# A change to a kernel

A Trainium2 kernel in raw Bass. Each change is traced through the code before it is run; then its result is given, and at the end why.

## The inputs

From the reference program:

~~~python
kernel_name = 'mk_xattn_ffn_d1_seqx_r4_383a61'
~~~

The reference program's inputs, by name, type and shape:

~~~text
x: float32 [1, 2048, 256]
ctx_768: float32 [1, 1601, 192]
mask_BxS2_bk0: bool [1, 1601]
L0_xattn_ln_x_g: float32 [192]
L0_xattn_ln_x_b: float32 [192]
L0_xattn_ln_l_g: float32 [256]
L0_xattn_ln_l_b: float32 [256]
L0_xattn_qn_g: float32 [64]
L0_xattn_kn_g: float32 [64]
L0_xattn_Wq: float32 [256, 256]
L0_xattn_Wkv: float32 [512, 192]
L0_xattn_Wlkv: float32 [512, 256]
L0_xattn_Wo: float32 [256, 256]
L0_xattn_bo: float32 [256]
L0_ffn_router_w: float32 [8, 256]
L0_ffn_w13: float32 [8, 256, 1024]
L0_ffn_w2: float32 [8, 512, 256]
~~~

## The kernel

This version passes the check below. Parts that the changes do not touch are left out, as marked.

~~~python
import concourse.bass as bass
from concourse import mybir
from contextlib import ExitStack
F32 = mybir.dt.float32
F32R = mybir.dt.float32r
I32 = mybir.dt.int32
U32 = mybir.dt.uint32
U8 = mybir.dt.uint8
ALU = mybir.AluOpType
ACT = mybir.ActivationFunctionType
AX = mybir.AxisListType.X
P = 128
TOK, DIM = 2048, 256
CTX, CIN = 1601, 192
H, D = 4, 64
E, I = 8, 512
NT = TOK // P
NC = -(-CTX // P)
NK = NC + NT
KEYS = NK * P
# ... lines 21 to 26 stand in the diff
NM = QB * NG
ROWS = 2 * TOK
BLK = P
NBLK = (ROWS - E) // BLK + E
EW = (DIM // P) * 2 * I + (I // P) * DIM
WC = 512
# ... lines 33 to 36 left out
class Step:
    def __init__(self, i, off):
        self.i, self.off = i, off
# ... lines 40 to 43 left out
    def half(self):
# ... lines 45 to 48 left out
    def back(self, k):
        return Step(self.i, self.off - k)
def run_steps(eng, lo, hi, body):
    if (hi - lo) % 2 or hi - lo < 4 or lo < 5:
        body(Step(None, lo))
        if hi - lo > 1:
            run_steps(eng, lo + 1, hi, body)
        return
    with eng.Fori(0, (hi - lo) // 2) as i:
        body(Step(i, lo))
        body(Step(i, lo + 1))
# ... lines 60 to 65 stand in the diff
        return at.enter_context(nc.sbuf_tensor(name, shape, dt))
    def bank(name, n=1, at=stack):
        return at.enter_context(nc.psum_tensor(name, [P, n, 512], F32))
    with stack:
        names = {}
        def sem(name):
            if name not in names:
                names[name] = stack.enter_context(nc.semaphore(name))
            return names[name]
        ident = sb("ident", [P, P])
# ... lines 76 to 84 left out
        pro = ExitStack()
        ctxt = sb("ctxt", [P, NC, CIN], at=pro)
# ... lines 87 to 92 stand in the diff
        hTe = sb("hTe", [P, 2, I // P, P], F32R)
        ysb = sb("ysb", [P, 2, DIM])
# ... lines 95 to 103 stand in the diff
        wc = sb("wc", [P, 2, 2 * DIM], at=t0)
        xT = sb("xT", [P, 2, 2, P], at=t0)
        m_u8 = sb("m_u8", [P, NC], U8, at=t0)
# ... lines 107 to 113 stand in the diff
        ss = sb("ss", [P, 2 * H], at=t0)
# ... lines 115 to 129 stand in the diff
        t1.close()
        top.close()
        t2 = ExitStack()
# ... lines 133 to 135 left out
        ost = sb("ost", [P, 2, DIM], at=t2)
# ... lines 137 to 181 left out
        W = sb("W", [P, E, 2, EW], F32R)
        ph = ExitStack()
        bX = [bank(f"bX{i}", at=ph) for i in range(2)]
        bA = [bank(f"bA{i}", at=ph) for i in range(2)]
        bV = [bank(f"bV{i}", at=ph) for i in range(2)]
        bK = bank("bK", at=ph)
        bSq = bank("bSq", at=ph)
        ph.close()
        bS = [bank(f"bS{i}", 2, at=ph) for i in range(2)]
        bM = bank("bM", 2, at=ph)
        bPV = bank("bPV", at=ph)
        bT = bank("bT", at=ph)
# ... lines 194 to 203 left out
        bH = bank("bH", at=ph)
# ... lines 205 to 223 stand in the diff
                if ch < n13:
                    k, c = divmod(ch * WC, 2 * I)
                    return w13[e, k * P:(k + 1) * P, c:c + WC]
                k = (ch - n13) * WC // DIM
                return w2[e, k * P:(k + WC // DIM) * P, :].rearrange("(k p) n -> p k n", p=P)
            def load(e, ch):
# ... lines 230 to 232 left out
                sp.dma_start(dst, src(e, ch)).then_inc(sem(f"raw{ch % 2}"), 16)
            load(0, 0)
# ... lines 235 to 243 stand in the diff
                    load(e + (ch + 2) // NCH, (ch + 2) % NCH)
            for ch in range(NCH):
# ... lines 246 to 254 stand in the diff
            xt = x.rearrange("(t p) d -> t p d", p=P)
            ot = out[0:TOK, :].rearrange("(t p) d -> t p d", p=P)
            xlt = xln_d.rearrange("(t p) d -> t p d", p=P)
            def load_x(s):
                sp.dma_start(xin[:, s.par, :], xt[s.v, :, :]).then_inc(sem(f"xin{s.par}"), 16)
# ... lines 260 to 288 left out
        def _(pool):
            def held():
                pool.sem_inc(sem("pool_held"), 1)
            pool.memset(ident[:], 0.0).then_inc(sem("id0"), 1)
            pool.memset(ctxt[:, NC - 1, :], 0.0).then_inc(sem("ctx_pad"), 1)
            pool.memset(mcol[:], 0.0).then_inc(sem("mc0"), 1)
            pool.wait_ge(sem("id0"), 1)
# ... lines 296 to 305 stand in the diff
                        pool.wait_ge(sem("kT_mm"), t.v - 1)
                    pool.wait_ge(sem("mcol"), 1)
                    held()
                    pool.tensor_copy(knat[:, t.par, :, D + 1], mcol[:, bass.ds(t.v, 1)].to_broadcast([P, H]))\
                        .then_inc(sem("kmask"), 1)
# ... lines 311 to 327 stand in the diff
                n = NCH * i + ch
                half = NCH // 2 * i + ch // 2
                pool.wait_ge(sem(f"raw{ch % 2}"), 16 * half + 16)
                return n, half
            def split_body(i, ch, first):
                n, half = split(i, ch)
                if not first:
                    pool.wait_ge(sem(f"wst{ch % 2}"), 32 * half)
# ... lines 336 to 349 stand in the diff
            pool.iota(iot_i[:], pattern=[[1, P]], base=0, channel_multiplier=0).then_inc(sem("iota"), 1)
# ... lines 351 to 394 left out
        def _(act):
# ... lines 396 to 405 left out
            act.dma_start(m_u8[:, 0:NC - 1], mask[0:(NC - 1) * P].rearrange("(t p) -> p t", p=P),
# ... lines 407 to 448 stand in the diff
                act.copy(Q1[D:2 * D, par, :], bT[0:D, 0, :]).then_inc(sem("q1h"), 1)
# ... lines 450 to 471 stand in the diff
                    if not (s.i is None and s.off < 2):
# ... lines 473 to 514 left out
        def _(dve):
            link_n = [0]
            def link(ins):
                link_n[0] += 1
# ... lines 519 to 524 stand in the diff
            link(dve.tensor_scalar(mcol[:, 0:NF], m_u8[:, 0:NF], -1.0, BIG, ALU.add, ALU.mult))
            link(dve.memset(mcol[:, NF:NC], -BIG))
            dve.tensor_scalar(mcol[0:CTX - NF * P, NF:NC], m_u8[0:CTX - NF * P, NF:NC], -1.0, BIG, ALU.add, ALU.mult)\
                .then_inc(sem("mcol"), 1)
# ... lines 529 to 558 stand in the diff
                        dve.wait_ge(sem("v_mm"), s.v - 1)
                    for k in range(2):
                        r = P if (k == 0 or a == 'l') else CIN - P
                        g0 = 0 if a == 'c' else 4
# ... lines 563 to 608 stand in the diff
            link(dve.tensor_tensor(va[:, L], rsd[:, L], rsd[:, L], ALU.mult))
            dve.tensor_tensor(va[:, L], va[:, L], mvs[:, L, 1], ALU.mult).then_inc(sem("v2"), 1)
# ... lines 611 to 628 stand in the diff
                dve.tensor_tensor(Q1[0:D, par, :], bT[0:D, 0, :], Q2[0:D, par, :].bitcast(F32), ALU.subtract)\
                    .then_inc(sem("q_lo"), 1)
            def piece(v, k):
                i, g = divmod(k, NG)
                w = min(PIECE, KEYS - g * PIECE)
                dve.wait_ge(sem("m_mm"), NM * v + k + 1)
                if w > 512:
                    src = bM[:, :, :].rearrange("p b c -> p (b c)")[:, 0:w]
                else:
                    src = bM[:, 0, 0:w]
                dve.tensor_reduce(mpart[:, i, g:g + 1], src, AX, ALU.max).then_inc(sem("m_red"), 1)
            def maxima(v):
                dve.wait_ge(sem("m_red"), NM * v + NM)
# ... lines 642 to 678 stand in the diff
                    if not (t.i is None and t.off < 2):
                        dve.wait_ge(sem(f"ox{t.par}"), 16 * t.half)
                        dve.wait_ge(sem(f"ol{t.par}"), 16 * t.half)
# ... lines 682 to 793 left out
            def ffn(s, x_, g, h):
# ... lines 795 to 809 left out
                if h:
                    t = s.back(2)
                    dve.wait_ge(sem("y_e"), t.v + 1)
                    if not (t.i is None and t.off < 2):
                        dve.wait_ge(sem(f"add{t.par}"), 16 * t.half)
                    dve.tensor_scalar(ysb[:, t.par, :], bY[:, 0, 0:DIM], wtab[:, bass.ds(t.v, 1)], None, ALU.mult)\
                        .then_inc(sem("ysb"), 1)
            for lo, hi, a in FFN_SEGMENTS:
                run_steps(dve, lo, hi, lambda s, a=a: ffn(s, *a))
# ... lines 819 to 825 stand in the diff
                        r = P if (k == 0 or a == 'l') else CIN - P
                        last = pe.transpose(bX[s.par][0:r, 0, k * P:(k + 1) * P],
                                            xn[:, s.par, k * P:k * P + r], ident[:])
                    last.then_inc(sem("xT_mm"), 1)
                if b:
# ... lines 831 to 870 stand in the diff
                pe.wait_ge(sem("qst"), v + 1)
                if not isinstance(v, int) or v:
                    pe.wait_ge(sem("c_row"), v)
# ... lines 874 to 880 stand in the diff
                if not (isinstance(v, int) and v == 0 and k == 0):
                    pe.wait_ge(sem("m_red"), NM * v + k)
# ... lines 883 to 950 stand in the diff
                if a:
                    pe.wait_ge(sem("ost"), s.v + 1)
                    for k in range(2):
                        last = pe.transpose(bFT[s.par][:, 0, k * P:(k + 1) * P], ost[:, s.par, k * P:(k + 1) * P],
                                            ident[:])
                    last.then_inc(sem("oT_mm"), 1)
                if b:
# ... lines 958 to 961 left out
                    for k in range(2):
                        last = pe.matmul(bFY[t.par][:, 0, 0:DIM], oT[:, t.par, k, :], wot[:, k, :],
# ... lines 964 to 1003 left out
            def ffn(s, x_, g, h):
# ... lines 1005 to 1025 left out
                if g:
                    for k in range(2):
                        last = three(bU[t.par][:, 0, :], xTe[:, t.par, 0, k, :], xTe[:, t.par, 1, k, :], W, eg,
                                     k * 2 * I + I, I, k == 0, k == 1)
                    last.then_inc(sem("u_mm"), 1)
                if x_:
# ... lines 1032 to 1034 left out
                    for k in range(2):
                        last = pe.transpose(bXe[:, 0, k * P:(k + 1) * P], xg[:, s.par, k * P:(k + 1) * P], ident[:])
                    last.then_inc(sem("xTe_mm"), 1)
                if h:
# ... lines 1039 to 1041 left out
                    for k in range(I // P):
                        last = three(bY[:, 0, 0:DIM], hTe[:, 0, k, :], hTe[:, 1, k, :], W, eh,
                                     2 * 2 * I + k * DIM, DIM, k == 0, k == I // P - 1)
# ... lines 1045 to 1050 stand in the diff
    import numpy as np
# ... lines 1052 to 1071 left out
~~~

## The check

Each version is built for the chip and then run in the instruction-level simulator with its race detector on. The run must end, and the outputs must be finite and agree with the reference within bounds. A version can fail by a data race, a semaphore race, a deadlock, NaN or inf, wrong values, a read of memory that it has not written, or a refusal by the build. The simulator fills memory that was never written with NaN and refuses most reads of bytes that still belong to an earlier tile.

## Change 1, to the kernel above

~~~diff
--- before.py
+++ after.py
@@ -21,6 +21,7 @@
 A = D + 2
 QB = 4
 NB = NT // QB
+VW = 2 * D + 1
 NP = (NK + 1) // 2
 PIECE = 1024
 NG = -(-KEYS // PIECE)
@@ -60,6 +61,7 @@
 def build(nc, x, ctx_in, mask, ln_x_g, ln_x_b, ln_l_g, ln_l_b, qn_g, kn_g, w_lat, w_ctx, wo_t, bo,
           router_t, w13, w2, out):
     xln_d = nc.dram_tensor("xln_d", [TOK, DIM], F32, kind="Internal").ap()
+    v_d = nc.dram_tensor("v_d", [H, P, NK, VW], F32, kind="Internal").ap()
     wsp_d = nc.dram_tensor("wsp_d", [E, P, 2, EW], F32, kind="Internal").ap()
     stack = ExitStack()
     def sb(name, shape, dt=F32, at=stack):
@@ -87,6 +89,8 @@
         knat = sb("knat", [P, 2, H, A], at=pro)
         xn = sb("xn", [P, 2, DIM], at=pro)
         pro.close()
+        Ph = sb("Ph", [P, 2, 2, QB * P], F32R, at=pro)
+        pro.close()
         xg = sb("xg", [P, 2, DIM])
         xTe = sb("xTe", [P, 2, 2, 2, P], F32R)
         hs = sb("hs", [P, I])
@@ -95,9 +99,8 @@
         big = ExitStack()
         S1 = sb("S1", [P, H, KEYS], F32R, at=big)
         S2 = sb("S2", [P, H, KEYS], F32R, at=big)
-        qnat = sb("qnat", [P, NT, H, A], at=big)
+        qnat = sb("qnat", [P, QB + H * NT, A], at=big)
         top = ExitStack()
-        V = sb("V", [P, NK, H, D + 1], at=top)
         t0 = ExitStack()
         xall = sb("xall", [P, NT, DIM], at=t0)
         wl = sb("wl", [P, 2, 3 * DIM], at=t0)
@@ -107,7 +110,7 @@
         gq = sb("gq", [P, 2, D], at=t0)
         gs = sb("gs", [P, D], at=t0)
         mvs = sb("mvs", [P, NK, 2], at=t0)
-        st6 = sb("st6", [P, 2, 6], at=t0)
+        st6 = sb("st6", [P, NK, 6], at=t0)
         rsd = sb("rsd", [P, NK], at=t0)
         sda = sb("sda", [P, NK], at=t0)
         va = sb("va", [P, NK], at=t0)
@@ -115,15 +118,20 @@
         nrm = sb("nrm", [P, 2 * H], at=t0)
         rn0 = sb("rn0", [P, 2 * H], at=t0)
         rn = sb("rn", [P, 2 * H], at=t0)
+        Vs = sb("Vs", [P, 2, H, VW], F32R, at=t0)
         t0.close()
         t1 = ExitStack()
+        V = sb("V", [P, 2, NK, VW], F32R, at=t1)
         Q1 = sb("Q1", [P, 2, QB * P], F32R, at=t1)
         Q2 = sb("Q2", [P, 2, QB * P], F32R, at=t1)
-        PT = sb("PT", [P, 2, 2, QB * P], at=t1)
+        part = ExitStack()
+        PT = sb("PT", [P, 2, 2, QB * P], at=part)
+        part.close()
+        Pl = sb("Pl", [P, 2, 2, QB * P], F32R, at=t1)
         qst = sb("qst", [P, QB, A], at=t1)
         wraw = sb("wraw", [P, 2, WC], at=t1)
         whi = sb("whi", [P, 2, WC], F32R, at=t1)
-        wlo = sb("wlo", [P, 2, WC], F32R, at=t1)
+        oT_a = sb("oT_a", [P, QB * P], at=t1)
         mpart = sb("mpart", [P, QB, NG], at=t1)
         cmax = sb("cmax", [P, QB], at=t1)
         orec = sb("orec", [P, QB], at=t1)
@@ -205,19 +213,33 @@
         bY = bank("bY", at=ph)
         ph.close()
         block = stack.enter_context(nc.Block())
+        q_by_head = qnat[:, QB:, :].rearrange("p (h t) a -> p h t a", t=NT)
         def heads(ap, lo=0, n=D):
             return ap.rearrange("p (h d) -> p h d", h=ap.shape[1] // n)
         @block.sync
         def _(sp):
-            sp.dma_start(ctxt[:, 0:NC - 1, :], ctx_in[0:(NC - 1) * P, :].rearrange("(t p) d -> p t d", p=P))\
-                .then_inc(sem("ctx_in"), 16)
+            for n, (lo, hi) in enumerate(CTX_LOADS):
+                sp.dma_start(ctxt[:, lo:hi, :], ctx_in[lo * P:hi * P, :].rearrange("(t p) d -> p t d", p=P))\
+                    .then_inc(sem(f"ctx_in{n}"), 16)
             sp.wait_ge(sem("ctx_pad"), 1)
             sp.dma_start(ctxt[0:CTX - (NC - 1) * P, NC - 1, :], ctx_in[(NC - 1) * P:CTX, :])\
-                .then_inc(sem("ctx_in2"), 16)
+                .then_inc(sem("ctx_in_l"), 16)
             sp.dma_start(xall[:], x.rearrange("(t p) d -> p t d", p=P)).then_inc(sem("x_in"), 16)
             sp.dma_start(wl[:], w_lat.rearrange("(k p) n -> p k n", p=P)).then_inc(sem("wl_in"), 16)
+            def v_store(s):
+                sp.wait_ge(sem("v_lo"), s.v + 1)
+                sp.dma_start(v_d[:, :, s.v, :].rearrange("h p c -> p h c"), Vs[:, s.par, :, :].bitcast(F32))\
+                    .then_inc(sem(f"v_st{s.par}"), 16)
+            run_steps(sp, 0, NK, v_store)
+            def v_load(h):
+                sp.dma_start(V[:, h % 2, :, :].bitcast(F32), v_d[h]).then_inc(sem(f"v_in{h % 2}"), 16)
+            for j in range(2):
+                sp.wait_ge(sem(f"v_st{j}"), (NK + 1 - j) // 2 * 16)
             sp.wait_ge(sem("klo"), NK)
             sp.wait_ge(sem("s1"), NK)
+            sp.wait_ge(sem("q_s"), NT)
+            v_load(0)
+            v_load(1)
             NCH = EW // WC
             def src(e, ch):
                 n13 = (DIM // P) * 2 * I // WC
@@ -235,9 +257,9 @@
             load(0, 1)
             def store(e, i, ch):
                 sp.wait_ge(sem("wsplit"), NCH * i + ch + 1)
-                for part, buf in enumerate((whi, wlo)):
-                    sp.dma_start(wsp_d[e, :, part, ch * WC:(ch + 1) * WC], buf[:, ch % 2, :].bitcast(F32))\
-                        .then_inc(sem(f"wst{ch % 2}"), 16)
+                for part, buf in enumerate((whi[:, ch % 2, :].bitcast(F32), wraw[:, ch % 2, :])):
+                    sp.dma_start(wsp_d[e, :, part, ch * WC:(ch + 1) * WC], buf).then_inc(sem(f"wst{ch % 2}"), 16)
+                sp.wait_ge(sem(f"wst{ch % 2}"), 32 * (NCH // 2 * i + ch // 2) + 32)
             with sp.Fori(0, E - 1) as e:
                 for ch in range(NCH):
                     store(e, e, ch)
@@ -246,9 +268,10 @@
                 store(E - 1, E - 1, ch)
                 if ch + 2 < NCH:
                     load(E - 1, ch + 2)
-            for j in range(2):
-                sp.wait_ge(sem(f"wst{j}"), E * NCH // 2 * 32)
-            sp.wait_ge(sem("o_ev"), 4 * NB)
+            for h in range(2, H):
+                sp.wait_ge(sem("pv"), 2 + NP * NB * (h - 1))
+                v_load(h)
+            sp.wait_ge(sem("o_ev"), UNITS + 1)
             sp.dma_start(bob[:], bo.partition_broadcast(P)).then_inc(sem("c_bo"), 16)
             sp.dma_start(wot[:], wo_t.rearrange("(k p) n -> p k n", p=P)).then_inc(sem("c_wo"), 16)
             sp.dma_start(rt[:], router_t.rearrange("(k p) n -> p k n", p=P)).then_inc(sem("c_rt"), 16)
@@ -296,10 +319,18 @@
             pool.affine_select(out=ident[:], in_=ident[:], compare_op=ALU.not_equal, fill=1.0, base=0,
                                pattern=[[-1, P]], channel_multiplier=1).then_inc(sem("ident"), 1)
             pool.memset(knat[:, :, :, D:D + 1], -1.0).then_inc(sem("kn0"), 1)
-            pool.memset(qnat[:, :, :, D:D + 1], 0.0).then_inc(sem("qn0"), 1)
-            pool.memset(qnat[:, :, :, D + 1:D + 2], 1.0).then_inc(sem("qn0"), 1)
-            pool.memset(V[:, :, :, D:D + 1], 1.0).then_inc(sem("v1"), 1)
-            def pro(s, mk, qs, s1):
+            pool.memset(Vs[:, :, :, D:D + 1].bitcast(F32), 1.0).then_inc(sem("v1"), 1)
+            pool.memset(qnat[:, :, D:D + 1], 0.0).then_inc(sem("qn0"), 1)
+            pool.memset(qnat[:, :, D + 1:D + 2], 1.0).then_inc(sem("qn0"), 1)
+            pool.wait_ge(sem("ident"), 1)
+            pool.wait_ge(sem("ctx_pad"), 1)
+            pool.wait_ge(sem("mc0"), 1)
+            pool.wait_ge(sem("kn0"), 1)
+            pool.wait_ge(sem("v1"), 1)
+            pool.wait_ge(sem("qn0"), 2)
+            pool.memset(S2[D:P, :, :].bitcast(F32), 0.0).then_inc(sem("s20"), 1)
+            pool.wait_ge(sem("s20"), 1)
+            def pro(s, mk, qs):
                 if mk:
                     t = s.back(1)
                     if not (t.i is None and t.off < 2):
@@ -311,17 +342,10 @@
                 if qs:
                     t = s.back(1 + NC)
                     pool.wait_ge(sem("q_n"), t.v + 1)
-                    pool.tensor_tensor(qnat[:, t.v, :, 0:D], qnat[:, t.v, :, 0:D],
+                    pool.tensor_tensor(q_by_head[:, :, t.v, 0:D], q_by_head[:, :, t.v, 0:D],
                                        gs[:].unsqueeze(1).to_broadcast([P, H, D]), ALU.mult)\
                         .then_inc(sem("q_s"), 1)
-                if s1:
-                    t = s.back(2)
-                    pool.wait_ge(sem("s2"), t.v + 1)
-                    held()
-                    pool.tensor_copy(S1[0:D, :, bass.ds(t.v * P, P)], S2[0:D, :, bass.ds(t.v * P, P)])\
-                        .then_inc(sem("s1"), 1)
-            for lo, hi, a in ((1, 2, (1, 0, 0)), (2, NC + 1, (1, 0, 1)), (NC + 1, NK + 1, (1, 1, 1)),
-                              (NK + 1, NK + 2, (0, 0, 1))):
+            for lo, hi, a in ((1, NC + 1, (1, 0)), (NC + 1, NK + 1, (1, 1))):
                 run_steps(pool, lo, hi, lambda s, a=a: pro(s, *a))
             NCH = EW // WC
             def split(i, ch):
@@ -336,14 +360,14 @@
                 held()
                 pool.tensor_copy(whi[:, ch % 2, :], wraw[:, ch % 2, :]).then_inc(sem("whi"), 1)
                 pool.wait_ge(sem("whi"), n + 1)
-                pool.tensor_tensor(wlo[:, ch % 2, :], wraw[:, ch % 2, :], whi[:, ch % 2, :].bitcast(F32),
+                pool.tensor_tensor(wraw[:, ch % 2, :].bitcast(F32R), wraw[:, ch % 2, :], whi[:, ch % 2, :].bitcast(F32),
                                    ALU.subtract).then_inc(sem("wsplit"), 1)
             for ch in range(NCH):
                 split_body(0, ch, ch < 2)
             with pool.Fori(1, E) as e:
                 for ch in range(NCH):
                     split_body(e, ch, False)
-            pool.wait_ge(sem("o_ev"), 4 * NB)
+            pool.wait_ge(sem("o_ev"), UNITS + 1)
             pool.wait_ge(sem("wst0"), E * NCH // 2 * 32)
             pool.wait_ge(sem("wst1"), E * NCH // 2 * 32)
             pool.memset(zrow[:], 0.0).then_inc(sem("zrow"), 1)
@@ -407,42 +431,50 @@
                           allow_slow_non_contiguous=True).then_inc(sem("m_in"), 16)
             act.dma_start(m_u8[0:CTX - (NC - 1) * P, NC - 1:NC],
                           mask[(NC - 1) * P:CTX].rearrange("(p a) -> p a", a=1)).then_inc(sem("m_in"), 16)
-            act.wait_ge(sem("st_c"), NC)
+            act.wait_ge(sem("bn"), NC)
             act.activation(sda[:, 0:NC], mvs[:, 0:NC, 1], ACT.Sqrt, bias=eps[:, 0:1]).then_inc(sem("sd_c"), 1)
             def pro(s, b, c):
                 if b:
-                    t = s.back(1)
-                    first = t.i is None and t.off == 0
+                    t = s.back(2)
+                    lo = 0 if b == 'l' else DIM
                     act.wait_ge(sem("qk_mm"), t.v + 1)
-                    if not first:
+                    if not (t.i is None and t.off < 1):
                         act.wait_ge(sem("ss"), t.v)
-                    lo = 0 if b == 'l' else DIM
                     act.activation(bSq[:, 0, lo:2 * DIM], bA[t.par][:, 0, lo:2 * DIM], ACT.Square)\
                         .then_inc(sem("sq"), 1)
+                kT = bK[0:A, 0, :].rearrange("p (h c) -> p h c", h=H)
+                if c:
+                    c_ = s.back(3)
+                    act.wait_ge(sem("kT_mm"), c_.v + 1)
+                    act.copy(S2[0:A, :, bass.ds(c_.v * P, P)], kT).then_inc(sem("s2"), 1)
+                if b:
                     act.wait_ge(sem("v_mm"), t.v + 1)
-                    act.copy(V[:, t.v, :, 0:D], heads(bV[t.par][:, 0, 0:DIM])).then_inc(sem("vcopy"), 1)
+                    if not (t.i is None and t.off < 2):
+                        act.wait_ge(sem(f"v_st{t.par}"), 16 * t.half)
+                    act.copy(Vs[:, t.par, :, 0:D], heads(bV[t.par][:, 0, 0:DIM])).then_inc(sem("v_hi"), 1)
+                    lo = 0 if b == 'l' else H
                     act.wait_ge(sem("ss"), t.v + 1)
-                    lo = 0 if b == 'l' else H
                     act.activation(nrm[:, lo:2 * H], ss[:, lo:2 * H], ACT.Sqrt, scale=1.0 / D)\
                         .then_inc(sem("nrm"), 1)
                 if c:
-                    t = s.back(2)
-                    act.wait_ge(sem("kT_mm"), t.v + 1)
-                    act.copy(S2[0:A, :, bass.ds(t.v * P, P)],
-                             bK[0:A, 0, :].rearrange("p (h c) -> p h c", h=H)).then_inc(sem("s2"), 1)
+                    act.copy(S1[0:D, :, bass.ds(c_.v * P, P)], kT[0:D]).then_inc(sem("s1"), 1)
             def lat_sd():
-                act.wait_ge(sem("st_l"), NT)
+                act.wait_ge(sem("bn"), NK)
                 act.activation(sda[:, NC:NK], mvs[:, NC:NK, 1], ACT.Sqrt, bias=eps[:, 0:1]).then_inc(sem("sd_l"), 1)
                 act.wait_ge(sem("v2"), 1)
                 act.activation(sda[:, NC:NK], va[:, NC:NK], ACT.Sqrt, bias=eps[:, 0:1]).then_inc(sem("sd_l"), 1)
-            for lo, hi, a in ((1, 2, ('c', 0)), (2, NC - 1, ('c', 1))):
-                run_steps(act, lo, hi, lambda s, a=a: pro(s, *a))
+            act.wait_ge(sem("v1"), 1)
+            act.wait_ge(sem("s20"), 1)
+            run_steps(act, 2, 3, lambda s: pro(s, 'c', 0))
+            run_steps(act, 3, LAT_AT + 2, lambda s: pro(s, 'c', 1))
             lat_sd()
-            for lo, hi, a in ((NC - 1, NC + 1, ('c', 1)), (NC + 1, NK + 1, ('l', 1)), (NK + 1, NK + 2, (0, 1))):
+            for lo, hi, a in ((LAT_AT + 2, NC + 2, ('c', 1)), (NC + 2, NK + 2, ('l', 1)), (NK + 2, NK + 3, (0, 1))):
                 run_steps(act, lo, hi, lambda s, a=a: pro(s, *a))
             act.sem_inc(sem("exp"), 2)
             act.wait_ge(sem("klo"), NK)
+            act.wait_ge(sem("q_s"), NT)
             act.wait_ge(sem("q1w"), 1)
+            act.wait_ge(sem("q20"), 1)
             def q_evac(v, par):
                 act.wait_ge(sem("qT_mm"), v + 1)
                 act.copy(Q2[0:A, par, :], bT[0:A, 0, :]).then_inc(sem("q2"), 1)
@@ -450,22 +482,28 @@
             def c_row(v, par):
                 act.wait_ge(sem("cT_mm"), v + 1)
                 act.copy(Q2[D:D + 1, par, :], bT[0:1, 0, :]).then_inc(sem("c_row"), 1)
+            def unit(u, j):
+                for p in range(NP):
+                    g = NP * u + p
+                    w = 2 if 2 * p + 1 < NK else 1
+                    sl = (NP * j + p) % 2
+                    act.wait_ge(sem("s_mm"), g + 1)
+                    act.wait_ge(sem("pv"), g + 1)
+                    act.activation(PT[:, sl, 0:w, :], bS[sl][:, 0:w, :], ACT.Exp).then_inc(sem("exp"), 1)
+                    act.wait_ge(sem("exp"), g + 3)
+                    act.copy(Ph[:, sl, 0:w, :], PT[:, sl, 0:w, :]).then_inc(sem("p_hi"), 1)
+                    if p == 0:
+                        q_evac(u + 1, (j + 1) % 2)
+                c_row(u + 1, (j + 1) % 2)
+                act.wait_ge(sem("pv"), NP * (u + 1) + 2)
+                act.wait_ge(sem("oT_a"), u + 1)
+                act.copy(oT_a[0:D + 1, :], bPV[0:D + 1, 0, :]).then_inc(sem("o_cp"), 1)
             q_evac(0, 0)
             c_row(0, 0)
-            with act.Fori(0, NB) as n:
-                for h in range(H):
-                    u = H * n + h
-                    for p in range(NP):
-                        g = NP * u + p
-                        w = 2 if 2 * p + 1 < NK else 1
-                        act.wait_ge(sem("s_mm"), g + 1)
-                        act.wait_ge(sem("pv"), g + 1)
-                        sl = (NP * h + p) % 2
-                        act.activation(PT[:, sl, 0:w, :], bS[sl][:, 0:w, :], ACT.Exp).then_inc(sem("exp"), 1)
-                        if p == 1:
-                            q_evac(u + 1, (h + 1) % 2)
-                        if p == NP - 2:
-                            c_row(u + 1, (h + 1) % 2)
+            for h in range(H):
+                with act.Fori(0, NB // 2) as i:
+                    for j in range(2):
+                        unit(NB * h + 2 * i + j, j)
             def fin(s, a, b, c):
                 if a:
                     act.wait_ge(sem("oT_mm"), s.v + 1)
@@ -519,6 +557,8 @@
                 ins.then_inc(sem("link"), 1)
                 dve.wait_ge(sem("link"), link_n[0])
             dve.memset(eps[:], LN_EPS).then_inc(sem("eps"), 1)
+            dve.memset(xT[CIN - P:P, :, 1, :], 0.0).then_inc(sem("xT0"), 1)
+            dve.memset(wc[CIN - P:P, 1, :], 0.0).then_inc(sem("wc0"), 1)
             dve.wait_ge(sem("m_in"), 32)
             dve.wait_ge(sem("mc0"), 1)
             NF = NC - 1
@@ -529,30 +569,29 @@
             dve.wait_ge(sem("gq"), 32)
             dve.scalar_tensor_tensor(gs[:], gq[:, 0, :], SCALE, gq[:, 1, :], ALU.mult, ALU.mult)\
                 .then_inc(sem("gs"), 1)
-            dve.wait_ge(sem("ctx_in"), 16)
-            def stats(src, t, n, done):
-                if n:
-                    dve.wait_ge(sem("bn"), n)
-                dve.bn_stats(st6[:, n % 2, :], src).then_inc(sem("bn0"), 1)
-                dve.wait_ge(sem("bn0"), n + 1)
-                dve.bn_aggr(mvs[:, t, :], st6[:, n % 2, :]).then_inc(sem("bn"), 1)
-                done and dve.wait_ge(sem("bn"), n + 1)
-                dve.sem_inc(sem(done), 1) if done else None
-            for t in range(NC):
-                if t == NC - 1:
-                    dve.wait_ge(sem("ctx_in2"), 16)
-                stats(ctxt[:, t, :], t, t, "st_c")
+            def stats(src, t):
+                dve.bn_stats(st6[:, t, :], src).then_inc(sem("bn0"), 1)
+            def aggregate(lo, hi):
+                for t in range(lo, hi):
+                    dve.wait_ge(sem("bn0"), t + 1)
+                    dve.bn_aggr(mvs[:, t, :], st6[:, t, :]).then_inc(sem("bn"), 1)
+            for n, (lo, hi) in enumerate(CTX_LOADS):
+                dve.wait_ge(sem(f"ctx_in{n}"), 16)
+                for t in range(lo, hi):
+                    stats(ctxt[:, t, :], t)
+            dve.wait_ge(sem("ctx_in_l"), 16)
+            stats(ctxt[:, NC - 1, :], NC - 1)
+            aggregate(0, NC)
             dve.wait_ge(sem("sd_c"), 1)
             link(dve.reciprocal(rsd[:, 0:NC], sda[:, 0:NC]))
-            def apply(s, kind):
-                t = s
+            def apply(t, kind):
                 src = ctxt[:, t.v, :] if kind == 'c' else xall[:, t.back(NC).v, :]
                 w = CIN if kind == 'c' else DIM
                 if not (t.i is None and t.off < 2):
                     dve.wait_ge(sem("xT_mm"), t.v - 1)
                 dve.tensor_scalar(xn[:, t.par, 0:w], src, mvs[:, t.v, 0:1], rsd[:, bass.ds(t.v, 1)],
                                   ALU.subtract, ALU.mult).then_inc(sem("ln"), 1)
-            def pro(s, a, b, c, ln):
+            def pro(s, a, ln, b, c):
                 if a:
                     dve.wait_ge(sem("xT_mm"), s.v + 1)
                     if not (s.i is None and s.off < 2):
@@ -563,46 +602,52 @@
                         dve.tensor_scalar(xT[0:r, s.par, k, :], bX[s.par][0:r, 0, k * P:(k + 1) * P],
                                           cols[0:r, g0 + k:g0 + k + 1], cols[0:r, g0 + 2 + k:g0 + 3 + k],
                                           ALU.mult, ALU.add).then_inc(sem("xT"), 1)
+                if ln:
+                    apply(s.back(-1), ln)
                 if b:
-                    t = s.back(1)
+                    t = s.back(2)
                     lo = 0 if b == 'l' else H
                     dve.wait_ge(sem("sq"), t.v + 1)
                     dve.tensor_reduce(ss[:, lo:2 * H], heads(bSq[:, 0, lo * D:2 * DIM]), AX, ALU.add)\
                         .then_inc(sem("ss"), 1)
                 if c:
-                    t = s.back(2)
-                    dve.wait_ge(sem("s2"), t.v + 1)
-                    dve.tensor_tensor(S1[D:2 * D, :, bass.ds(t.v * P, P)],
+                    c_ = s.back(3)
+                    dve.wait_ge(sem("s2"), c_.v + 1)
+                    dve.tensor_tensor(S1[D:2 * D, :, bass.ds(c_.v * P, P)],
                                       bK[0:D, 0, :].rearrange("p (h c) -> p h c", h=H),
-                                      S2[0:D, :, bass.ds(t.v * P, P)].bitcast(F32), ALU.subtract)\
+                                      S2[0:D, :, bass.ds(c_.v * P, P)].bitcast(F32), ALU.subtract)\
                         .then_inc(sem("klo"), 1)
                 if b:
-                    t = s.back(1)
+                    dve.wait_ge(sem("v_hi"), t.v + 1)
+                    dve.tensor_tensor(Vs[:, t.par, :, D + 1:VW], heads(bV[t.par][:, 0, 0:DIM]),
+                                      Vs[:, t.par, :, 0:D].bitcast(F32), ALU.subtract).then_inc(sem("v_lo"), 1)
                     dve.wait_ge(sem("nrm"), t.v + 1)
                     dve.tensor_scalar(rn0[:, lo:2 * H], nrm[:, lo:2 * H], RMS_EPS, None, ALU.max)\
                         .then_inc(sem("rn0"), 1)
                     dve.wait_ge(sem("rn0"), t.v + 1)
                     dve.reciprocal(rn[:, lo:2 * H], rn0[:, lo:2 * H]).then_inc(sem("rn"), 1)
                     dve.wait_ge(sem("rn"), t.v + 1)
-                    if b == 'l':
-                        dve.tensor_tensor(qnat[:, t.back(NC).v, :, 0:D], heads(bA[t.par][:, 0, 0:DIM]),
-                                          rn[:, 0:H].unsqueeze(2).to_broadcast([P, H, D]), ALU.mult)\
-                            .then_inc(sem("q_n"), 1)
                     if not (t.i is None and t.off < 2):
                         dve.wait_ge(sem("kT_mm"), t.v - 1)
                     dve.tensor_tensor(knat[:, t.par, :, 0:D], heads(bA[t.par][:, 0, DIM:2 * DIM]),
                                       rn[:, H:2 * H].unsqueeze(2).to_broadcast([P, H, D]), ALU.mult)\
                         .then_inc(sem("knat"), 1)
-                if ln:
-                    apply(s.back(-1), ln)
+                    if b == 'l':
+                        dve.tensor_tensor(q_by_head[:, :, t.back(NC).v, 0:D], heads(bA[t.par][:, 0, 0:DIM]),
+                                          rn[:, 0:H].unsqueeze(2).to_broadcast([P, H, D]), ALU.mult)\
+                            .then_inc(sem("q_n"), 1)
             dve.wait_ge(sem("cols"), 128)
             apply(Step(None, 0), 'c')
-            run_steps(dve, 0, 1, lambda s: pro(s, 'c', 0, 0, 'c'))
-            run_steps(dve, 1, 2, lambda s: pro(s, 'c', 'c', 0, 'c'))
-            run_steps(dve, 2, NC - 1, lambda s: pro(s, 'c', 'c', 1, 'c'))
+            dve.wait_ge(sem("xT0"), 1)
+            dve.wait_ge(sem("v1"), 1)
+            run_steps(dve, 0, 2, lambda s: pro(s, 'c', 'c', 0, 0))
+            run_steps(dve, 2, 3, lambda s: pro(s, 'c', 'c', 'c', 0))
+            run_steps(dve, 3, LAT_AT + 1, lambda s: pro(s, 'c', 'c', 'c', 1))
             dve.wait_ge(sem("x_in"), 16)
             for t in range(NT):
-                stats(xall[:, t, :], NC + t, NC + t, "st_l")
+                stats(xall[:, t, :], NC + t)
+            aggregate(NC, NK)
+            run_steps(dve, LAT_AT + 1, LAT_AT + 2, lambda s: pro(s, 'c', 'c', 'c', 1))
             L = slice(NC, NK)
             dve.wait_ge(sem("sd_l"), 1)
             link(dve.reciprocal(rsd[:, L], sda[:, L]))
@@ -611,18 +656,23 @@
             dve.wait_ge(sem("sd_l"), 2)
             link(dve.reciprocal(va[:, L], sda[:, L]))
             link(dve.tensor_tensor(rsd[:, L], rsd[:, L], va[:, L], ALU.mult))
-            for lo, hi, a in ((NC - 1, NC, ('c', 'c', 1, 'l')), (NC, NC + 1, ('l', 'c', 1, 'l')),
-                              (NC + 1, NK - 1, ('l', 'l', 1, 'l')), (NK - 1, NK, ('l', 'l', 1, 0)),
-                              (NK, NK + 1, (0, 'l', 1, 0)), (NK + 1, NK + 2, (0, 0, 1, 0))):
+            for lo, hi, a in ((LAT_AT + 2, NC - 1, ('c', 'c', 'c', 1)), (NC - 1, NC, ('c', 'l', 'c', 1)),
+                              (NC, NC + 2, ('l', 'l', 'c', 1)), (NC + 2, NK - 1, ('l', 'l', 'l', 1)),
+                              (NK - 1, NK, ('l', 0, 'l', 1)), (NK, NK + 2, (0, 0, 'l', 1)),
+                              (NK + 2, NK + 3, (0, 0, 0, 1))):
                 run_steps(dve, lo, hi, lambda s, a=a: pro(s, *a))
             dve.wait_ge(sem("q_s"), NT)
             dve.wait_ge(sem("s1"), NK)
             dve.wait_ge(sem("nrm"), NK)
+            for j in range(2):
+                dve.wait_ge(sem(f"v_st{j}"), (NK + 1 - j) // 2 * 16)
             dve.memset(cmax[:], 0.0).then_inc(sem("q1w"), 1)
-            def q_stage(v, blk, h):
+            dve.memset(Q2[D:P, :, :].bitcast(F32), 0.0).then_inc(sem("q20"), 1)
+            dve.memset(oT_a[:], 1.0).then_inc(sem("o_cp"), 1)
+            def q_stage(v, src):
                 if not isinstance(v, int) or v:
                     dve.wait_ge(sem("qT_mm"), v)
-                dve.tensor_copy(qst[:], qnat[:, bass.ds(blk * QB, QB), h, :]).then_inc(sem("qst"), 1)
+                dve.tensor_copy(qst[:], qnat[:, bass.ds(QB + src * QB, QB), :]).then_inc(sem("qst"), 1)
             def q_lo(v, par):
                 dve.wait_ge(sem("q2"), v + 1)
                 dve.wait_ge(sem("q1h"), v + 1)
@@ -642,37 +692,52 @@
                 if not isinstance(v, int) or v:
                     dve.wait_ge(sem("cT_mm"), v)
                 dve.tensor_reduce(cmax[:], mpart[:], AX, ALU.max).then_inc(sem("cmax"), 1)
+            def o_out(v):
+                dve.wait_ge(sem("oT_a"), v + 1)
+                o = bT[:, 0, 0:QB * (D + 1)].rearrange("p (i d) -> p i d", i=QB)
+                dve.reciprocal(orec[:], o[:, :, D]).then_inc(sem("orec"), 1)
+                dve.wait_ge(sem("orec"), v + 1)
+                dve.tensor_tensor(qnat[:, bass.ds(v * QB, QB), 0:D], o[:, :, 0:D],
+                                  orec[:].unsqueeze(2).to_broadcast([P, QB, D]), ALU.mult).then_inc(sem("o_ev"), 1)
+            def unit(u, j, last):
+                q_stage(u + 1, (u + 1) % UNITS if last else u + 1)
+                for p in range(NP):
+                    g = NP * u + p
+                    w = 2 if 2 * p + 1 < NK else 1
+                    sl = (NP * j + p) % 2
+                    if (p, 0) in SLOTS:
+                        piece(u + 1, SLOTS.index((p, 0)))
+                    dve.wait_ge(sem("p_hi"), g + 1)
+                    dve.tensor_tensor(Pl[:, sl, 0:w, :], PT[:, sl, 0:w, :],
+                                      Ph[:, sl, 0:w, :].bitcast(F32), ALU.subtract).then_inc(sem("p_lo"), 1)
+                    if p == 0:
+                        q_lo(u + 1, (j + 1) % 2)
+                    if p == 2:
+                        o_out(u)
+                    if (p, 1) in SLOTS:
+                        piece(u + 1, SLOTS.index((p, 1)))
+                    if p == SLOTS[-1][0]:
+                        maxima(u + 1)
             dve.wait_ge(sem("q1w"), 1)
-            q_stage(0, 0, 0)
+            q_stage(0, 0)
             q_lo(0, 0)
             for k in range(NM):
                 piece(0, k)
             maxima(0)
-            with dve.Fori(0, NB) as n:
-                for h in range(H):
-                    u = H * n + h
-                    nxt, hn = (n, h + 1) if h + 1 < H else ((n + 1) % NB, 0)
-                    q_stage(u + 1, nxt, hn)
-                    q_lo(u + 1, hn % 2)
-                    for k in range(NM):
-                        piece(u + 1, k)
-                    maxima(u + 1)
-                    dve.wait_ge(sem("pv"), NP * (u + 1) + 2)
-                    pv = bPV[:, 0, 0:QB * (D + 1)].rearrange("p (i d) -> p i d", i=QB)
-                    dve.reciprocal(orec[:], pv[:, :, D]).then_inc(sem("orec"), 1)
-                    dve.wait_ge(sem("orec"), u + 1)
-                    dve.tensor_tensor(qnat[:, bass.ds(n * QB, QB), h, 0:D], pv[:, :, 0:D],
-                                      orec[:].unsqueeze(2).to_broadcast([P, QB, D]), ALU.mult)\
-                        .then_inc(sem("o_ev"), 1)
+            for h in range(H):
+                with dve.Fori(0, NB // 2) as i:
+                    for j in range(2):
+                        unit(NB * h + 2 * i + j, j, h == H - 1 and j == 1)
+            o_out(UNITS)
             dve.wait_ge(sem("wst0"), E * (EW // WC) // 2 * 32)
             dve.wait_ge(sem("wst1"), E * (EW // WC) // 2 * 32)
-            dve.wait_ge(sem("o_ev"), H * NB)
+            dve.wait_ge(sem("o_ev"), UNITS + 1)
             dve.wait_ge(sem("c_bo"), 16)
             def fin(s, a, b, d):
                 if a:
                     if not (s.i is None and s.off < 2):
                         dve.wait_ge(sem("oT_mm"), s.v - 1)
-                    dve.tensor_copy(heads(ost[:, s.par, :]), qnat[:, s.v, :, 0:D]).then_inc(sem("ost"), 1)
+                    dve.tensor_copy(heads(ost[:, s.par, :]), q_by_head[:, :, s.v, 0:D]).then_inc(sem("ost"), 1)
                 if b:
                     t = s.back(1)
                     dve.wait_ge(sem(f"xin{t.par}"), 16 * t.half + 16)
@@ -819,7 +884,17 @@
         @block.tensor
         def _(pe):
             pe.wait_ge(sem("ident"), 1)
-            def pro(s, a, b, c):
+            def pro(s, c, a, b):
+                if c:
+                    t = s.back(3)
+                    pe.wait_ge(sem("knat"), t.v + 1)
+                    pe.wait_ge(sem("kmask"), t.v + 1)
+                    if not (t.i is None and t.off < 1):
+                        pe.wait_ge(sem("s1"), t.v)
+                        pe.wait_ge(sem("klo"), t.v)
+                    for h in range(H):
+                        last = pe.transpose(bK[0:A, 0, h * P:(h + 1) * P], knat[:, t.par, h, :], ident[:])
+                    last.then_inc(sem("kT_mm"), 1)
                 if a:
                     pe.wait_ge(sem("ln"), s.v + 1)
                     for k in range(2):
@@ -831,40 +906,32 @@
                     t = s.back(1)
                     pe.wait_ge(sem("xT"), 2 * t.v + 2)
                     if not (t.i is None and t.off < 2):
-                        pe.wait_ge(sem("vcopy"), t.v - 1)
+                        pe.wait_ge(sem("v_lo"), t.v - 1)
                         pe.wait_ge(sem("knat"), t.v - 1)
+                        if b == 'l':
+                            q = t.back(NC + 2)
+                            if not (q.i is None and q.off < 0):
+                                pe.wait_ge(sem("q_n"), q.v + 1)
                     w, lo = (wl, 0) if b == 'l' else (wc, DIM)
-                    rows = (P, P) if b == 'l' else (P, CIN - P)
                     n = 2 * DIM - lo
                     for k in range(2):
-                        r = rows[k]
-                        last = pe.matmul(bA[t.par][:, 0, lo:2 * DIM], xT[0:r, t.par, k, :], w[0:r, k, 0:n],
+                        last = pe.matmul(bA[t.par][:, 0, lo:2 * DIM], xT[:, t.par, k, :], w[:, k, 0:n],
                                          start=k == 0, stop=k == 1)
                     last.then_inc(sem("qk_mm"), 1)
                     for k in range(2):
-                        r = rows[k]
-                        last = pe.matmul(bV[t.par][:, 0, 0:DIM], xT[0:r, t.par, k, :], w[0:r, k, n:n + DIM],
+                        last = pe.matmul(bV[t.par][:, 0, 0:DIM], xT[:, t.par, k, :], w[:, k, n:n + DIM],
                                          start=k == 0, stop=k == 1)
                     last.then_inc(sem("v_mm"), 1)
-                if c:
-                    t = s.back(2)
-                    pe.wait_ge(sem("knat"), t.v + 1)
-                    pe.wait_ge(sem("kmask"), t.v + 1)
-                    if not (t.i is None and t.off < 1):
-                        pe.wait_ge(sem("s2"), t.v)
-                        pe.wait_ge(sem("klo"), t.v)
-                    for h in range(H):
-                        last = pe.transpose(bK[0:A, 0, h * P:(h + 1) * P], knat[:, t.par, h, :], ident[:])
-                    last.then_inc(sem("kT_mm"), 1)
             pe.wait_ge(sem("kn0"), 1)
-            run_steps(pe, 0, 1, lambda s: pro(s, 'c', 0, 0))
+            run_steps(pe, 0, 1, lambda s: pro(s, 0, 'c', 0))
             pe.wait_ge(sem("wc_in"), 16)
             pe.wait_ge(sem("wc_in2"), 16)
-            run_steps(pe, 1, 2, lambda s: pro(s, 'c', 'c', 0))
-            run_steps(pe, 2, NC, lambda s: pro(s, 'c', 'c', 1))
+            pe.wait_ge(sem("wc0"), 1)
+            run_steps(pe, 1, 3, lambda s: pro(s, 0, 'c', 'c'))
+            run_steps(pe, 3, NC, lambda s: pro(s, 1, 'c', 'c'))
             pe.wait_ge(sem("wl_in"), 16)
-            for lo, hi, a in ((NC, NC + 1, ('l', 'c', 1)), (NC + 1, NK, ('l', 'l', 1)),
-                              (NK, NK + 1, (0, 'l', 1)), (NK + 1, NK + 2, (0, 0, 1))):
+            for lo, hi, a in ((NC, NC + 1, (1, 'l', 'c')), (NC + 1, NK, (1, 'l', 'l')),
+                              (NK, NK + 1, (1, 0, 'l')), (NK + 1, NK + 3, (1, 0, 0))):
                 run_steps(pe, lo, hi, lambda s, a=a: pro(s, *a))
             pe.sem_inc(sem("pv"), 2)
             def q_T(v):
@@ -874,7 +941,7 @@
                 for i in range(QB):
                     last = pe.transpose(bT[0:A, 0, i * P:(i + 1) * P], qst[:, i, :], ident[:])
                 last.then_inc(sem("qT_mm"), 1)
-            def piece(v, h, k):
+            def piece(v, h, par, k):
                 i, g = divmod(k, NG)
                 if k == 0:
                     pe.wait_ge(sem("q2"), v + 1)
@@ -883,68 +950,90 @@
                 lo, hi = g * PIECE, min((g + 1) * PIECE, KEYS)
                 for b, c in enumerate(range(lo, hi, 512)):
                     w = min(512, hi - c)
-                    last = pe.matmul(bM[:, b, 0:w], Q2[0:A, h % 2, i * P:(i + 1) * P], S2[0:A, h, c:c + w],
+                    last = pe.matmul(bM[:, b, 0:w], Q2[:, par, i * P:(i + 1) * P], S2[:, h, c:c + w],
                                      start=True, stop=True)
                 last.then_inc(sem("m_mm"), 1)
             def c_T(v):
                 pe.wait_ge(sem("cmax"), v + 1)
-                pe.wait_ge(sem("q1h"), v + 1)
-                pe.wait_ge(sem("q_lo"), v + 1)
+                if isinstance(v, int) and v == 0:
+                    pe.wait_ge(sem("q1h"), 1)
+                    pe.wait_ge(sem("q_lo"), 1)
+                else:
+                    pe.wait_ge(sem("o_ev"), v)
                 for i in range(QB):
                     last = pe.transpose(bT[0:1, 0, i * P:(i + 1) * P], cmax[:, i:i + 1], ident[:])
                 last.then_inc(sem("cT_mm"), 1)
+            def o_T(v):
+                pe.wait_ge(sem("o_cp"), v + 1)
+                if not isinstance(v, int):
+                    pe.wait_ge(sem("q1h"), v + 2)
+                    pe.wait_ge(sem("q_lo"), v + 2)
+                else:
+                    pe.wait_ge(sem("c_row"), v + 1)
+                for i in range(QB):
+                    last = pe.transpose(bT[:, 0, i * (D + 1):(i + 1) * (D + 1)], oT_a[0:D + 1, i * P:(i + 1) * P],
+                                        ident[0:D + 1, 0:D + 1])
+                last.then_inc(sem("oT_a"), 1)
             pe.wait_ge(sem("klo"), NK)
             pe.wait_ge(sem("s1"), NK)
-            pe.wait_ge(sem("vcopy"), NK)
-            pe.wait_ge(sem("v1"), 1)
+            pe.wait_ge(sem("v_lo"), NK)
+            pe.wait_ge(sem("q20"), 1)
             q_T(0)
             for k in range(NM):
-                piece(0, 0, k)
+                piece(0, 0, 0, k)
             c_T(0)
-            slots = [(p, 0) for p in range(2, NP - 2)] + [(p, 1) for p in range(2, 2 + NM - (NP - 4))]
-            slots.sort()
-            with pe.Fori(0, NB) as n:
-                for h in range(H):
-                    u = H * n + h
-                    hn = (h + 1) % H
-                    def scores(p):
-                        g = NP * u + p
-                        sl = (NP * h + p) % 2
-                        if p == 0:
-                            pe.wait_ge(sem("c_row"), u + 1)
-                        pe.wait_ge(sem("exp"), g + 1)
-                        for j, c in enumerate(range(2 * p, min(2 * p + 2, NK))):
-                            pe.matmul(bS[sl][:, j, :], S1[:, h, c * P:(c + 1) * P], Q1[:, h % 2, :],
-                                      start=True, stop=False)
-                            last = pe.matmul(bS[sl][:, j, :], S2[0:A, h, c * P:(c + 1) * P], Q2[0:A, h % 2, :],
-                                             start=False, stop=True)
-                        last.then_inc(sem("s_mm"), 1)
-                    def outputs(p):
-                        g = NP * u + p
-                        sl = (NP * h + p) % 2
-                        if p == 0:
-                            pe.wait_ge(sem("o_ev"), u)
-                        pe.wait_ge(sem("exp"), g + 3)
-                        for j, c in enumerate(range(2 * p, min(2 * p + 2, NK))):
-                            for i in range(QB):
-                                last = pe.matmul(bPV[:, 0, i * (D + 1):(i + 1) * (D + 1)],
-                                                 PT[:, sl, j, i * P:(i + 1) * P], V[:, c, h, :],
-                                                 start=c == 0 and i == 0, stop=c == NK - 1,
-                                                 skip_group_check=True)
-                        last.then_inc(sem("pv"), 1)
-                    for p in range(NP):
-                        scores(p)
-                        if p == 1:
-                            q_T(u + 1)
-                        if (p, 0) in slots:
-                            piece(u + 1, hn, slots.index((p, 0)))
-                        if p == NP - 1:
-                            c_T(u + 1)
-                        if p:
-                            outputs(p - 1)
-                        if (p, 1) in slots:
-                            piece(u + 1, hn, slots.index((p, 1)))
-                    outputs(NP - 1)
+            def unit(h, u, j, hn):
+                def scores(p):
+                    g = NP * u + p
+                    sl = (NP * j + p) % 2
+                    if p == 0:
+                        pe.wait_ge(sem("c_row"), u + 1)
+                    pe.wait_ge(sem("exp"), g + 1)
+                    for b, c in enumerate(range(2 * p, min(2 * p + 2, NK))):
+                        pe.matmul(bS[sl][:, b, :], S1[:, h, c * P:(c + 1) * P], Q1[:, j, :], start=True, stop=False)
+                        last = pe.matmul(bS[sl][:, b, :], S2[:, h, c * P:(c + 1) * P], Q2[:, j, :],
+                                         start=False, stop=True)
+                    last.then_inc(sem("s_mm"), 1)
+                def outputs(p):
+                    g = NP * u + p
+                    sl = (NP * j + p) % 2
+                    if p == 0:
+                        pe.wait_ge(sem("o_cp"), u + 1)
+                    tiles = list(enumerate(range(2 * p, min(2 * p + 2, NK))))
+                    pe.wait_ge(sem("p_hi"), g + 1)
+                    for b, c in tiles:
+                        pe.matmul(bPV[0:D + 1, 0, :], V[:, h % 2, c, 0:D + 1], Ph[:, sl, b, :],
+                                  start=c == 0, stop=False, skip_group_check=True)
+                        pe.matmul(bPV[0:D, 0, :], V[:, h % 2, c, D + 1:VW], Ph[:, sl, b, :],
+                                  start=False, stop=False, skip_group_check=True)
+                    pe.wait_ge(sem("p_lo"), g + 1)
+                    for b, c in tiles:
+                        last = pe.matmul(bPV[0:D + 1, 0, :], V[:, h % 2, c, 0:D + 1],
+                                         Pl[:, sl, b, :],
+                                         start=False, stop=c == NK - 1, skip_group_check=True)
+                    last.then_inc(sem("pv"), 1)
+                for p in range(NP):
+                    scores(p)
+                    if p == 0:
+                        q_T(u + 1)
+                    if (p, 0) in SLOTS:
+                        piece(u + 1, hn, (j + 1) % 2, SLOTS.index((p, 0)))
+                    if p == 2:
+                        o_T(u)
+                    if p >= 2:
+                        outputs(p - 2)
+                    if (p, 1) in SLOTS:
+                        piece(u + 1, hn, (j + 1) % 2, SLOTS.index((p, 1)))
+                c_T(u + 1)
+                outputs(NP - 2)
+                outputs(NP - 1)
+            for h in range(H):
+                pe.wait_ge(sem(f"v_in{h % 2}"), 16 * (h // 2) + 16)
+                with pe.Fori(0, NB // 2) as i:
+                    for j in range(2):
+                        hn = h if j == 0 else (h + (i + 1) // (NB // 2)) % H
+                        unit(h, NB * h + 2 * i + j, j, hn)
+            o_T(UNITS)
             pe.wait_ge(sem("c_wo"), 16)
             pe.wait_ge(sem("c_rt"), 16)
             def fin(s, a, b, c, d):
@@ -1045,6 +1134,11 @@
                     last.then_inc(sem("y_e"), 1)
             for lo, hi, a in FFN_SEGMENTS:
                 run_steps(pe, lo, hi, lambda s, a=a: ffn(s, *a))
+UNITS = H * NB
+CTX_LOADS = ((0, 2), (2, NC - 1))
+LAT_AT = 6
+SLOTS = sorted([(p, 0) for p in range(1, NP - 1)] + [(p, 1) for p in (4, 7, 10)])
+assert len(SLOTS) == NM
 FFN_SEGMENTS = ((0, 1, (1, 0, 0)), (1, 2, (1, 1, 0)), (2, NBLK, (1, 1, 1)), (NBLK, NBLK + 1, (0, 1, 1)),
                 (NBLK + 1, NBLK + 2, (0, 0, 1)))
 def kernel(**inputs):
~~~

### Trace

1. Hunks in order.
- `VW` = 129.
- DRAM scratch `v_d` [4, 128, 29, 129].
- `Ph` is laid over the closed `pro` stack (`ctxt`).
- `qnat` becomes [P, 68, 66]; `V` leaves `top`.
- `st6` gets one row per tile; `Vs` joins `t0`.
- `t1` gains `V` (two heads), `Pl`, `oT_a` and loses `wlo`. `part` closes after `PT`, so `Pl` takes the bytes of `PT`.
- SP: split context loads, `v_store`, `v_load`, in-place weight split, `o_ev` waits 17.
- Pool: memsets of `Vs` and `S2[D:P]`; the `s1` copy moves to ACT.
- ACT: prologue shifted a step; Exp, `Ph` copy, `oT_a` copy.
- DVE: zero pads, batched stats, `v_lo`, `p_lo`, `o_out`.
- PE: full-row matmuls, `o_T`, float32r PV into `bPV`; `bT` gains a user.
- Constants: NC 13, NK 29, NP 15, NM 16, UNITS 16. SLOTS holds 13 + 3 = 16, matching the assert.

2. Space per partition. `S1` + `S2` = 2 × 59392; `qnat` 17952; sum 136736. `t1`: `V` 29928, `Q1`/`Q2` 8192, `PT`/`Pl` 8192, `qst` 1056, `wraw`/`whi` 8192, `oT_a` 2048: about 57.7 KB, 15.2 KB above the old 42.4 KB, and `qnat` adds 1056. In `t0` the peak falls, since the 30160 bytes of `V` give way to 4128 of `Vs`. The persistent tiles are left out, so the total cannot be formed.

3. Are the full-row operands written?
- `xT[64:128, :, 1, :]` and `wc[64:128, 1, :]` are zeroed; PE waits `wc0`, and `xT0` reaches PE through the `xT` counts.
- `S2[D:P]`: ACT waits `s20` before writing rows 0:66.
- `Q2[D:P]`: `q20` is waited by ACT and PE. `Q2` lies near `t1` offset 34024, on `wc`/`xT` bytes; the memset follows `nrm` ≥ 29 and both `v_st` waits, so every prologue matmul is done.
- The four front slots of `qnat` are first written by `o_out(0)` and never read in columns 0:D.

4. `Vs` and `v_d`. The column D memset is waited as `v1` by ACT and DVE. ACT rewrites slot t after `v_st{par}` ≥ 16·half. Store t+2 needs `v_lo` t+3, which needs that wait, so one DMA per semaphore is in flight. Final counts: 15 × 16 = 240 and 14 × 16 = 224, as `(NK + 1 - j) // 2 * 16` gives. `bV[par]` is read by ACT, then DVE after `v_hi`, and freed by `v_lo` ≥ t−1.

5. Prologue cycle? At step s PE needs `knat`(s−3), `s1` and `klo`(s−4), all from DVE/ACT step s−1. ACT reaches `lat_sd` after step 7; DVE step 7 needs `nrm` 6 from ACT step 7; `bn` ≥ 29 comes from `aggregate`, ahead of DVE step 7. `sd_l` 1, `v2`, `sd_l` 2 alternate. Pool's `kmask`(t) needs `kT_mm` t−1 and `q_s`(j) needs DVE step j+15, ahead of the mask for tile j+14, which PE wants at step j+17. The chain moves forward.

6. Bank `bK`. ACT step s issues `act.copy(S2[0:A, ...], kT).then_inc(sem("s2"), 1)`, and at the end of the step `act.copy(S1[0:D, ...], kT[0:D]).then_inc(sem("s1"), 1)`. DVE reads `bK[0:D]` for `klo` after `s2` only. Is DVE's read ordered against the second ACT read? For c_ = 0 (step 3, t = 1) ACT waits `ss` ≥ 2, issues the `nrm` Sqrt, then the `S1` copy. DVE issues the `ss` reduce, then waits `s2` ≥ 1 and issues `klo`. So `ss` completing releases ACT just as `klo` starts; ACT never waits `klo` before the `S1` copy, and DVE never waits `s1` before `klo`. In the last step, c_ = 28, b = 0: the two ACT copies are adjacent and `klo` starts on `s2`. Both read partitions 0:64 of one bank. The Trainium skill, page PSUM — Partial Sum Buffer, states that a ScalarE read with a VectorE read on one bank × quadrant collides. In the old code the `S1` copy was SBUF to SBUF on Pool. This pair is an unordered bank conflict by that rule; whether the simulator's detector counts read against read, the Trainium skill does not say.

7. `PT`/`Pl` aliasing. Exp g+2 overwrites slot sl after `pv` ≥ g+3, which means outputs(g) completed, itself after `p_hi` and `p_lo` g+1. DVE writes `Pl` after `p_hi`, exactly in place over `PT`. Every read under each name follows a write under that name. `Ph` on `ctxt` is first written after `klo` ≥ 29.

8. Bank `bT` in unit u. `q_T(u+1)` waits `c_row` ≥ u+1. ACT copies, then DVE `q_lo` after `q2` and `q1h`. `o_T(u)` waits `q1h`, `q_lo` ≥ u+2; `o_out(u)` waits `oT_a`; `c_T(u+1)` waits `o_ev` ≥ u+1; `c_row` waits `cT_mm`. At the end `o_T(16)` waits `c_row` ≥ 17. For `bPV`: `o_cp` starts at 1 from the memset; ACT copies after `pv` ≥ 15(u+1)+2 and `oT_a` ≥ u+1; outputs(0) of u+1 waits `o_cp` ≥ u+2. One engine at a time on both banks.

9. Interleaving deadlock? PE trip p: scores(p), piece, outputs(p−2). DVE trip p: piece, then `p_lo`(p) after `p_hi`, which needs `pv` ≥ g+1, outputs(p−2), issued in PE trip p. At p = 4 PE's (4,0) needs DVE's (3,0); PE's (4,1) needs DVE's (4,0), which follows `p_lo`(3), available after PE trip 3. `c_T` needs `cmax` from DVE trip 13, needing outputs(11) only. ACT runs Exp(14) before `c_row`; it needs outputs(12), issued before `c_T`. Nothing loops back.

10. Output index. `o_out(v)` writes slots 4v..4v+3 = QB + 4(v−1), the q slots of unit v−1, i.e. head h, tokens 4·blk + i. `q_stage` read them two units earlier, ordered through `qst` → PE → `oT_a`. `q_stage(16)` reads unit 0's outputs, finite and unused.

11. Weights and V reload. `store` now waits `wst` ≥ 32·(half+1) before `load` rewrites `wraw`. `v_load(2)` waits `pv` ≥ 62 (2 + 4 × 15), `v_load(3)` 122; PE waits `v_in0` ≥ 32 at h = 2. These follow the weight loop, which depends on Pool; the later `held` users on Pool are not printed. The first two `v_load`s overwrite `xall`/`wl` after `v_st`, `klo`, `s1`, `q_s`.

12. Accumulation. `start=c == 0` clears quadrants 0–2 of `bPV`; later matmuls add. Row 64 sums P through the ones column. The Trainium skill, page DMA: Bandwidth & Descriptors, makes a float32r destination a cast; `V[...].bitcast(F32)` keeps the SP load plain.

13. Weighing. Initialisation, counts, indices and deadlock checks close. The one open place is step 6: two readers of `bK` with no semaphore between them, on all 29 key tiles. Space in step 2 stays unsummed and ranks second. The forecast is a PSUM bank conflict on `bK` in the prologue, first at tile 0, with a pass remaining likely enough if read-against-read goes unflagged.

Verdict before the run: it fails with a data race (chance of passing: 42 in 100).

### Result

The version failed with a data race.

~~~text
PsumBankConflict: PSUM bank conflict (core 0): Activation READ(bK) and the earlier DVE READ(bK) both use PSUM bank 6, partitions 0-31, and nothing orders them: the earlier instruction is DVE instruction #54 and engine Activation is only synchronized with DVE instructions through #53.
Prior Instruction I-2363 : DVE TensorTensor wait:S[s2]>=1 out=[dt.float32r@S1_set+950272:[[14848, 64], [3712, 4], [1, 128]]] in=[dt.float32@bK_set:[[512, 64], [1, 512]], dt.float32@S2_set:[[14848, 64], [3712, 4], [1, 128]]] op=AluOpType.subtract  update:S[klo]++1
Current Instruction I-872 : ACT TensorCopy out=[dt.float32r@S1_set:[[14848, 64], [3712, 4], [1, 128]]] in=[dt.float32@bK_set:[[512, 64], [1, 512]]]  update:S[s1]++1
~~~

## Trying a fix

Step 6 found this pair: DVE #54 is the `klo` subtract reading `bK` (bank 6) after `s2`; the ACT read is the `S1` copy signalling `s1`, synchronized only through DVE #53. That copy must wait for its own tile's `klo`; the order `s2`, `klo`, `s1` keeps the change's copy on ACT.

~~~diff
--- before.py
+++ after.py
@@ -458,4 +458,5 @@
                         .then_inc(sem("nrm"), 1)
                 if c:
+                    act.wait_ge(sem("klo"), c_.v + 1)
                     act.copy(S1[0:D, :, bass.ds(c_.v * P, P)], kT[0:D]).then_inc(sem("s1"), 1)
             def lat_sd():
~~~

ACT now starts the second `bK` read only after DVE's read completes. No loop closes: `klo` needs `sq` and `s2`, both issued earlier in the same ACT step, and the next `klo` needs a later `s2`. In step 7 it comes before `lat_sd` on both engines. The risk left is a second fault behind the first, since the attention loops and left-out waits are unproven by this run. Chance of passing: 72 in 100.

The patched version passed the check.

The pass confirms the cause: with `klo` awaited before the `S1` copy, the two readers of `bK` are ordered, so the patch cures the fault. It was not run on a chip. "That copy must wait for its own tile's `klo`" is too strong: reading `S2` after `s2`, as Pool did, would also leave `bK` to ordered readers. The patch gives up any overlap of the copy with the subtract, and keeps the copy on ScalarE.

## Why change 1 failed

The rule comes from the Trainium skill, page PSUM — Partial Sum Buffer: two engines that access one bank × quadrant at the same time collide, read against read included. In the passing kernel ScalarE read `bK` once per tile, DVE waited `s2` for that read, and Pool made the `S1` copy from `S2` in SBUF. The change made that copy a second ScalarE read of `bK`, with no semaphore between it and DVE's read for `klo`.

On a chip (not run) an overlap would, by that page, raise `PSUM_COLLISION` and mostly give the readers wrong data.

The trace in hindsight. Step 6 decided it.

Step 2 is false in "15.2 KB above the old 42.4 KB": the new `t1` is 57704 bytes, but the old one, all of it printed, is 29824. With the old `V` of 30160 bytes beneath it in `top` that makes 59984, so the new layout takes 2280 bytes less there. Step 3 is false in "on `wc`/`xT` bytes": by the printed sizes `wc` and `xT` end at `t0` offset 28672, beneath `V`, while `Q2` at 34024 starts on the tail of `Vs`; the `v_st` waits cover that, so its conclusion stands.

The first result settles two doubts: the detector counts read against read, and the space left unsummed in step 2 fits, since the build succeeded. The pass of the patched version shows that no second fault of the attention loops was hidden behind the first, and that the unprinted lines behind step 11's doubt about `held` raise none in the check.

To carry over. When a copy is moved to another engine or its source moves from SBUF to PSUM, list every TensorE, ScalarE and VectorE access to that bank and check that semaphores order each cross-engine pair that shares a 32-partition quadrant, reads against reads included.
